# Expert down-projection of the last FFN: register-selected weight piece for the low-part matmul on the tensor engine

A Trainium2 kernel in raw Bass, reviewed for correctness before it was run.

## The reference

~~~python
import numpy as np
import jax
import jax.numpy as jnp
def _softmax(x, axis=-1):
    return jax.nn.softmax(x, axis=axis)
def _gelu(x):
    return jax.nn.gelu(x, approximate=True)
def _silu(x):
    return jax.nn.silu(x)
def _sigmoid(x):
    return jax.nn.sigmoid(x)
def _layernorm(x, axis=-1, eps=1e-05):
    m = jnp.mean(x, axis=axis, keepdims=True)
    v = jnp.var(x, axis=axis, keepdims=True)
    return (x - m) / jnp.sqrt(v + eps)
def _scatter_add(tgt, idx, src, axis=0):
    return tgt.at[idx].add(src)
def _segment_sum(src, seg, n):
    return jax.ops.segment_sum(src, seg, n)
kernel_name = 'mk_gnn_ffn_d2_gnn_r8_ccc0ea'
def setup_inputs(seed: int=0):
    np.random.seed(seed)
    _w = jnp.asarray
    def _rec_inputs():
        import jax
        import jax.numpy as jnp
        _gk = jax.random.key(seed)
        x = 0.5 + 0.2886 * jax.random.normal(jax.random.fold_in(_gk, 1), (1250, 1024), jnp.float32)
        _s = jax.random.randint(jax.random.fold_in(_gk, 2), (10000,), 0, 1250, jnp.int32)
        _d = jax.random.randint(jax.random.fold_in(_gk, 3), (10000,), 0, 1250, jnp.int32)
        _loop = jnp.arange(1250, dtype=jnp.int32)
        src = jnp.concatenate([_s, _d, _loop])
        dst = jnp.concatenate([_d, _s, _loop])
        _o = jnp.argsort(dst, stable=True)
        src = src[_o]
        dst = dst[_o]
        edge_type_8 = jax.random.randint(jax.random.fold_in(_gk, 12), (21250,), 0, 8, jnp.int32)
        edge_weight = jax.random.uniform(jax.random.fold_in(_gk, 13), (21250,), jnp.float32, 0.0, 0.999998)
        return (x, src, dst, edge_type_8, edge_weight)
    x, src, dst, edge_type_8, edge_weight = _rec_inputs()
    def _L0_gnn_setup():
        import jax, jax.numpy as jnp
        import numpy as np
        N_NODES = 6250
        N_EDGES = 100000
        IN_SIZE = 1024
        EMB = 500
        key = jax.random.key(seed)
        ks = jax.random.split(key, 9)
        x = jax.random.uniform(ks[0], (N_NODES, IN_SIZE), dtype=jnp.float32)
        edge_index = jax.random.randint(ks[1], (2, N_EDGES), 0, N_NODES, dtype=jnp.int32)
        edge_weight = jax.random.uniform(ks[2], (N_EDGES,), dtype=jnp.float32)
        s = 0.05
        wenc = jax.random.normal(ks[3], (EMB, IN_SIZE), dtype=jnp.float32) * s
        benc = jax.random.normal(ks[4], (EMB,), dtype=jnp.float32) * s
        wdec = jax.random.normal(ks[5], (IN_SIZE, EMB), dtype=jnp.float32) * s
        bdec = jax.random.normal(ks[6], (IN_SIZE,), dtype=jnp.float32) * s
        conv_weight = jax.random.normal(ks[7], (EMB, EMB), dtype=jnp.float32) * 0.1
        lin_weight = jax.random.normal(ks[8], (EMB, EMB), dtype=jnp.float32) * 0.1 + jnp.eye(EMB, dtype=jnp.float32)
        return {'x': x, 'edge_index': edge_index, 'edge_weight': edge_weight, 'wenc': wenc, 'benc': benc, 'wdec': wdec, 'bdec': bdec, 'conv_weight': conv_weight, 'lin_weight': lin_weight}
    _L0_gnn_all = _L0_gnn_setup()
    _L0_gnn_in = {k: v for k, v in _L0_gnn_all.items() if k in ('wenc', 'benc', 'wdec', 'bdec', 'conv_weight', 'lin_weight')}
    del _L0_gnn_all
    def _L0_ffn_setup():
        import jax, jax.numpy as jnp
        import numpy as np
        B, S, D, H, E, K = (4, 256, 1024, 512, 4, 2)
        key = jax.random.key(seed)
        ks = jax.random.split(key, 7)
        s1 = 1.0 / np.sqrt(D)
        s2 = 1.0 / np.sqrt(H)
        return {'x': jax.random.normal(ks[0], (B, S, D), jnp.float32), 'w1': jax.random.uniform(ks[1], (E, D, H), jnp.float32, -s1, s1), 'b1': jax.random.uniform(ks[2], (E, H), jnp.float32, -s1, s1), 'w2': jax.random.uniform(ks[3], (E, H, D), jnp.float32, -s2, s2), 'b2': jax.random.uniform(ks[4], (E, D), jnp.float32, -s2, s2), 'wr': jax.random.uniform(ks[5], (D, E), jnp.float32, -s1, s1), 'br': jax.random.uniform(ks[6], (E,), jnp.float32, -s1, s1)}
    _L0_ffn_all = _L0_ffn_setup()
    _L0_ffn_in = {k: v for k, v in _L0_ffn_all.items() if k in ('w1', 'b1', 'w2', 'b2', 'wr', 'br')}
    del _L0_ffn_all
    def _L1_gnn_setup():
        import jax, jax.numpy as jnp
        import numpy as np
        N, D, R, E = (1250, 1024, 8, 10000)
        def _rgcn(x, edge_index, edge_type, weight, root, bias):
            src, dst = (edge_index[0], edge_index[1])
            msgs = x[src]
            out = x @ root + bias
            n = x.shape[0]
            for r in range(weight.shape[0]):
                mask = (edge_type == r).astype(x.dtype)
                sums = jax.ops.segment_sum(msgs * mask[:, None], dst, num_segments=n)
                cnt = jax.ops.segment_sum(mask, dst, num_segments=n)
                mean = sums / jnp.maximum(cnt, 1.0)[:, None]
                out = out + mean @ weight[r]
            return out
        key = jax.random.key(seed)
        ks = jax.random.split(key, 8)
        s = 1.0 / np.sqrt(D)
        x = jax.random.normal(ks[0], (N, D), dtype=jnp.float32)
        edge_index = jax.random.randint(ks[1], (2, E), 0, N, dtype=jnp.int64)
        edge_type = jax.random.randint(ks[2], (E,), 0, R, dtype=jnp.int64)
        weight = jax.random.normal(ks[3], (R, D, D), dtype=jnp.float32) * s
        root = jax.random.normal(ks[4], (D, D), dtype=jnp.float32) * s
        bias = jnp.zeros((D,), dtype=jnp.float32)
        w_gate = jax.random.normal(ks[5], (2 * D, D), dtype=jnp.float32) * (1.0 / np.sqrt(2 * D))
        b_gate = jnp.zeros((D,), dtype=jnp.float32)
        return {'x': x, 'edge_index': edge_index, 'edge_type': edge_type, 'weight': weight, 'root': root, 'bias': bias, 'w_gate': w_gate, 'b_gate': b_gate}
    _L1_gnn_all = _L1_gnn_setup()
    _L1_gnn_in = {k: v for k, v in _L1_gnn_all.items() if k in ('weight', 'root', 'bias', 'w_gate', 'b_gate')}
    del _L1_gnn_all
    def _L1_ffn_setup():
        import jax, jax.numpy as jnp
        import numpy as np
        D_MODEL = 1024
        D_FF = 512
        NUM_EXPERTS = 8
        key = jax.random.key(seed)
        ks = jax.random.split(key, 8)
        scale_in = 1.0 / np.sqrt(D_MODEL)
        scale_ff = 1.0 / np.sqrt(D_FF)
        x = jax.random.normal(ks[0], (4, 256, D_MODEL), dtype=jnp.float32)
        gate_w = jax.random.uniform(ks[1], (NUM_EXPERTS, D_MODEL), jnp.float32, -scale_in, scale_in)
        gate_b = jax.random.uniform(ks[2], (NUM_EXPERTS,), jnp.float32, -scale_in, scale_in)
        expert_bias = jnp.zeros((NUM_EXPERTS,), dtype=jnp.float32)
        w1 = jax.random.uniform(ks[3], (NUM_EXPERTS, D_MODEL, D_FF), jnp.float32, -scale_in, scale_in)
        b1 = jax.random.uniform(ks[4], (NUM_EXPERTS, D_FF), jnp.float32, -scale_in, scale_in)
        w2 = jax.random.uniform(ks[5], (NUM_EXPERTS, D_FF, D_MODEL), jnp.float32, -scale_ff, scale_ff)
        b2 = jax.random.uniform(ks[6], (NUM_EXPERTS, D_MODEL), jnp.float32, -scale_ff, scale_ff)
        return {'x': x, 'gate_w': gate_w, 'gate_b': gate_b, 'expert_bias': expert_bias, 'w1': w1, 'b1': b1, 'w2': w2, 'b2': b2}
    _L1_ffn_all = _L1_ffn_setup()
    _L1_ffn_in = {k: v for k, v in _L1_ffn_all.items() if k in ('gate_w', 'gate_b', 'expert_bias', 'w1', 'b1', 'w2', 'b2')}
    del _L1_ffn_all
    return {'x': x, 'src': src, 'dst': dst, 'edge_type_8': edge_type_8, 'edge_weight': edge_weight, 'L0_gnn_wenc': _L0_gnn_in['wenc'], 'L0_gnn_benc': _L0_gnn_in['benc'], 'L0_gnn_wdec': _L0_gnn_in['wdec'], 'L0_gnn_bdec': _L0_gnn_in['bdec'], 'L0_gnn_conv_weight': _L0_gnn_in['conv_weight'], 'L0_gnn_lin_weight': _L0_gnn_in['lin_weight'], 'L0_ffn_w1': _L0_ffn_in['w1'], 'L0_ffn_b1': _L0_ffn_in['b1'], 'L0_ffn_w2': _L0_ffn_in['w2'], 'L0_ffn_b2': _L0_ffn_in['b2'], 'L0_ffn_wr': _L0_ffn_in['wr'], 'L0_ffn_br': _L0_ffn_in['br'], 'L1_gnn_weight': _L1_gnn_in['weight'], 'L1_gnn_root': _L1_gnn_in['root'], 'L1_gnn_bias': _L1_gnn_in['bias'], 'L1_gnn_w_gate': _L1_gnn_in['w_gate'], 'L1_gnn_b_gate': _L1_gnn_in['b_gate'], 'L1_ffn_gate_w': _L1_ffn_in['gate_w'], 'L1_ffn_gate_b': _L1_ffn_in['gate_b'], 'L1_ffn_expert_bias': _L1_ffn_in['expert_bias'], 'L1_ffn_w1': _L1_ffn_in['w1'], 'L1_ffn_b1': _L1_ffn_in['b1'], 'L1_ffn_w2': _L1_ffn_in['w2'], 'L1_ffn_b2': _L1_ffn_in['b2']}
def reference(x, src, dst, edge_type_8, edge_weight, L0_gnn_wenc, L0_gnn_benc, L0_gnn_wdec, L0_gnn_bdec, L0_gnn_conv_weight, L0_gnn_lin_weight, L0_ffn_w1, L0_ffn_b1, L0_ffn_w2, L0_ffn_b2, L0_ffn_wr, L0_ffn_br, L1_gnn_weight, L1_gnn_root, L1_gnn_bias, L1_gnn_w_gate, L1_gnn_b_gate, L1_ffn_gate_w, L1_ffn_gate_b, L1_ffn_expert_bias, L1_ffn_w1, L1_ffn_b1, L1_ffn_w2, L1_ffn_b2):
    import jax
    import jax.numpy as jnp
    def _L0_gnn_ref(x, edge_index, edge_weight, wenc, benc, wdec, bdec, conv_weight, lin_weight):
        import jax, jax.numpy as jnp
        import numpy as np
        N_NODES = 6250
        N_EDGES = 100000
        IN_SIZE = 1024
        EMB = 500
        h = jax.nn.sigmoid(x @ wenc.T + benc)
        h2 = h @ conv_weight
        src, dst = (edge_index[0], edge_index[1])
        msgs = h2[src] * edge_weight[:, None]
        agg = jax.ops.segment_sum(msgs, dst, num_segments=x.shape[0])
        hout = agg + h @ lin_weight.T
        p = hout @ wdec.T + bdec
        return p
    def _L0_ffn_ref(x, w1, b1, w2, b2, wr, br):
        import jax, jax.numpy as jnp
        import numpy as np
        B, S, D, H, E, K = (4, 256, 1024, 512, 4, 2)
        Bx, Sx, Dx = x.shape
        xf = x.reshape(-1, Dx)
        logits = xf @ wr + br
        topk_vals, topk_idx = jax.lax.top_k(logits, K)
        gates = jax.nn.softmax(topk_vals, axis=-1)
        h = jax.nn.gelu(jnp.einsum('nd,edh->enh', xf, w1) + b1[:, None, :], approximate=False)
        y = jnp.einsum('enh,ehd->end', h, w2) + b2[:, None, :]
        c = jnp.einsum('eh,ehd->ed', jax.nn.gelu(b1, approximate=False), w2) + b2
        c_sum = c.sum(axis=0)
        yt = jnp.transpose(y, (1, 0, 2))
        y_sel = jnp.take_along_axis(yt, topk_idx[:, :, None], axis=1)
        c_sel = c[topk_idx]
        out = jnp.einsum('nk,nkd->nd', gates, y_sel - c_sel + c_sum[None, None, :])
        return out.reshape(Bx, Sx, Dx)
    def _L1_gnn_ref(x, edge_index, edge_type, weight, root, bias, w_gate, b_gate):
        import jax, jax.numpy as jnp
        import numpy as np
        N, D, R, E = (1250, 1024, 8, 10000)
        def _rgcn(x, edge_index, edge_type, weight, root, bias):
            src, dst = (edge_index[0], edge_index[1])
            msgs = x[src]
            out = x @ root + bias
            n = x.shape[0]
            for r in range(weight.shape[0]):
                mask = (edge_type == r).astype(x.dtype)
                sums = jax.ops.segment_sum(msgs * mask[:, None], dst, num_segments=n)
                cnt = jax.ops.segment_sum(mask, dst, num_segments=n)
                mean = sums / jnp.maximum(cnt, 1.0)[:, None]
                out = out + mean @ weight[r]
            return out
        u = _rgcn(x, edge_index, edge_type, weight, root, bias)
        z = jnp.concatenate([u, x], axis=1) @ w_gate + b_gate
        h = jnp.tanh(u) * z + x * (1.0 - z)
        return h
    def _L1_ffn_ref(x, gate_w, gate_b, expert_bias, w1, b1, w2, b2):
        import jax, jax.numpy as jnp
        import numpy as np
        D_MODEL = 1024
        D_FF = 512
        NUM_EXPERTS = 8
        gate_logits = jnp.einsum('bsd,ed->bse', x, gate_w) + gate_b + expert_bias
        top_idx = jnp.argmax(gate_logits, axis=-1)
        out = jnp.zeros_like(x)
        for e in range(NUM_EXPERTS):
            mask = (top_idx == e)[..., None].astype(x.dtype)
            h = jax.nn.relu(jnp.einsum('bsd,df->bsf', x, w1[e]) + b1[e])
            y = jnp.einsum('bsf,fd->bsd', h, w2[e]) + b2[e]
            out = out + mask * y
        return out
    edge_index = jnp.stack([src, dst])
    x = x + _L0_gnn_ref(_layernorm(x, axis=-1), edge_index, edge_weight, L0_gnn_wenc, L0_gnn_benc, L0_gnn_wdec, L0_gnn_bdec, L0_gnn_conv_weight, L0_gnn_lin_weight)
    x = x + _L0_ffn_ref(_layernorm(x, axis=-1)[None], L0_ffn_w1, L0_ffn_b1, L0_ffn_w2, L0_ffn_b2, L0_ffn_wr, L0_ffn_br)[0]
    x = x + _L1_gnn_ref(_layernorm(x, axis=-1), edge_index, edge_type_8, L1_gnn_weight, L1_gnn_root, L1_gnn_bias, L1_gnn_w_gate, L1_gnn_b_gate)
    x = x + _L1_ffn_ref(_layernorm(x, axis=-1)[None], L1_ffn_gate_w, L1_ffn_gate_b, L1_ffn_expert_bias, L1_ffn_w1, L1_ffn_b1, L1_ffn_w2, L1_ffn_b2)[0]
    return x
_drawn_inputs = setup_inputs
def setup_inputs(seed=0):
    import zlib
    import numpy as np
    out = dict(_drawn_inputs(seed))
    spreads = {'L1_gnn_bias': (0.0, 0.694),
     'L1_gnn_b_gate': (0.0, 0.745),
     'L1_ffn_expert_bias': (0.0, 0.616)}
    factors = {'L0_gnn_benc': 3.094,
     'L0_gnn_bdec': 8.0,
     'L0_ffn_w1': 4.139,
     'L0_ffn_b1': 8.0,
     'L0_ffn_w2': 3.948,
     'L0_ffn_b2': 8.0,
     'L0_ffn_wr': 5.093,
     'L0_ffn_br': 22.935,
     'L1_ffn_gate_w': 3.125,
     'L1_ffn_gate_b': 8.0,
     'L1_ffn_w1': 3.697,
     'L1_ffn_b1': 34.825,
     'L1_ffn_w2': 3.104,
     'L1_ffn_b2': 30.443}
    for name, (base, spread) in spreads.items():
        noise = np.random.default_rng([zlib.crc32(name.encode()), seed]).standard_normal(out[name].shape)
        drawn = base * np.exp(spread * noise) if base else spread * noise
        out[name] = jnp.asarray(drawn.astype(out[name].dtype))
    for name, factor in factors.items():
        out[name] = (out[name] * factor).astype(out[name].dtype)
    return out
~~~

## The kernel before

This version passed the check below.

Parts that the change does not touch are left out, as marked.

~~~python
from contextlib import ExitStack
import concourse.bass as bass
import numpy as np
from concourse import mybir
F32 = mybir.dt.float32
F32R = mybir.dt.float32r
BF16 = mybir.dt.bfloat16
I32 = mybir.dt.int32
U32 = mybir.dt.uint32
ALU = mybir.AluOpType
ACT = mybir.ActivationFunctionType
AX = mybir.AxisListType
P = 128
N_NODES = 1250
D = 1024
NT = -(-N_NODES // P)
NPAD = NT * P
LAST = N_NODES - (NT - 1) * P
KD = D // P
HALF = 512
EMB = 500
EMBP = 512
EMBC = EMBP - 8
KE = EMBP // P
N_EDGES = 21250
ET = -(-N_EDGES // P)
RING = 8
RING0 = 16
BATCH = 4
SCATTERED = 47
PAIRS = (N_EDGES + NT * (2 * P - 1)) // (2 * P)
SLOTS = 2 * PAIRS
RING1 = 5
CHANGE, END = 4, 8
def slot_steps(m):
    return (5, 7) if m == 0 else (0, 2, 4, 5, 7) if m % 3 == 0 else (1, 3, 5, 7)
SLOT_AT = [sum(len(slot_steps(i)) for i in range(m)) for m in range(NT + 1)]
UNIT_SLOTS = SLOT_AT[NT] + CHANGE
assert SLOTS % RING == 0 and 4 * UNIT_SLOTS + END - CHANGE == SLOTS
REL = 8
E0 = 4
HID = 512
KH = HID // P
E1 = 8
TSLOTS = -(-((N_NODES + E1 * (P - 1)) // P) // 2) * 2
EPS = 1e-5
RELBITS = 3
ROWSHIFT = 14
NOWHERE = float((1 << 20) + P - 1)
TOKG = [(0, 512), (512, 512), (1024, 256)]
MOEG = [(7, 3), (0, 4), (4, 3)]
MOE_POS = [0, 3, 7]
SUMROW = LAST
PERMUTED = ET - SCATTERED
LIN_AT = [8 + 16 * m for m in range(NT)]
UNIT_ENC, UNIT_CONVLIN, UNIT_DEC = 0, 1, 2
SPLIT_Y = 2 * E0 * len(MOEG)
SPLIT_ROOT = SPLIT_Y + 2 * REL
SPLIT_GATE = SPLIT_ROOT + 2
SPLIT_TOP = SPLIT_GATE + 2
T_LN1 = 0
T_AGG = T_LN1 + 2 * NT
T_LN2 = T_AGG + NT
T_LN3 = T_LN2 + 2 * NT
T_U = T_LN3 + 2 * NT
T_LN4 = T_U + 2 * NT
T_SLOT = T_LN4 + 2 * NT
A_ENC = 0
A_H2 = A_ENC + KE * len(TOKG)
A_LIN = A_H2 + NT
A_UP = A_LIN + NT
A_Y = A_UP + E0 * KH * len(MOEG)
V_PRE = 0
V_DEC = 1
V_ROUTE = V_DEC + 2 * NT
V_DOWN = V_ROUTE + len(TOKG) + 1
V_ROOT = V_DOWN + E0 * 2 * NT
V_GATE0 = V_ROOT + 2 * NT
V_GATE = V_GATE0 + 2 * NT
# ... lines 80 to 82 left out
V_SLOT = V_LIST2 + 1
O_Y = NT
O_MOE = O_Y + 2 * NT * REL
RAW_Y = 16 * 3 * E0 * len(MOEG)
FREE_Y = 13 * E0 * len(MOEG)
# ... lines 88 to 91 left out
def build(nc, a, out):
    ctx = ExitStack()
    with ctx:
        def sb(name, shape, dt=F32):
            return ctx.enter_context(nc.sbuf_tensor(name, shape, dt))
        def sem(name):
            return ctx.enter_context(nc.semaphore(name))
        def dram(name, shape):
            return nc.dram_tensor(name, shape, F32, kind="Internal").ap()
# ... lines 101 to 117 left out
        X = place("X", "x", [P, NT, D])
        XT = place("XT", "xt", [P, KD, NPAD])
        U = place("U", "u", [P, NT * D])
        W = place("W", "w", [P, 2, 8 * HALF])
        room = place("room", "room", [P, 4, D])
        rows_h2 = XT[:].rearrange("p k n -> p (k n)")[:, 0:RING0 * EMBP].rearrange("p (b n) -> p b n", n=EMBP)
        XN = place("XN", "xn", [P, 2, D])
        OS = place("OS", "os", [P, 4, HALF])
# ... lines 126 to 236 left out
        slot_exp = sb("slot_exp", [P, TSLOTS], I32)
        slot_new = sb("slot_new", [P, TSLOTS], I32)
        slot_tmp = sb("slot_tmp", [P, TSLOTS])
        b_dec = place("b_dec", "os", [P, D])[:]
# ... lines 241 to 252 left out
        tok_hh = [place(f"tok_hh{b}", "u", [P, KH, P], F32R, skip=n * D) for b, n in enumerate((5, 9))]
        tok_hl = [place(f"tok_hl{b}", "u", [P, KH, P], F32R, skip=n * D + HID) for b, n in enumerate((5, 9))]
        tok_b1 = U[:, 6 * D:7 * D].rearrange("p (b n) -> p b n", b=2)
        tok_b2 = U[:, 7 * D:9 * D].rearrange("p (b n) -> p b n", b=2)
        tok_w1h, tok_w1l = (place(f"tok_w1{x}", "xt", [P, KD, HID], F32R, skip=i * 8 * HALF) for i, x in enumerate("hl"))
        tok_w2h, tok_w2l = (place(f"tok_w2{x}", "w", [P, 2 * KH, HALF], F32R, skip=i * 8 * HALF) for i, x in enumerate("hl"))
        tok_raw1 = [place("tok_raw1_0", "room", [P, KD, HID]), place("tok_raw1_1", "x", [P, KD, HID])]
        tok_raw2 = [[place(f"tok_raw2_0{h}", "x", [P, KH, HALF], skip=(8 + 4 * h) * HALF) for h in range(2)],
# ... lines 261 to 264 left out
        pairs = [ctx.enter_context(nc.psum_tensor(f"pair{i}", [P, D], F32)) for i in range(4)]
# ... lines 266 to 334 left out
        def rows_of(m):
            return P if m < NT - 1 else LAST
        def os_uses(k, n):
            return (n - k + 3) // 4
        @block.sync
        def _(sp):
# ... lines 341 to 343 left out
            for i in range(2):
                lo, hi = (0, 4) if i == 0 else (4, NT - 1)
                sp.dma_start(X[:, lo:hi, :], tiles[:, lo:hi, :]).then_inc(x_in[i], 16)
            sp.wait_ge(pad_zero, 1)
# ... lines 348 to 375 left out
            with sp.Fori(0, E0) as e:
                for g in range(len(MOEG)):
                    i = len(MOEG) * e + g
                    sp.wait_ge(wl_ready, 16 * i + 1)
                    src = a["L0_ffn_w1"][bass.ds(e, 1), :, :].rearrange("e (k p) n -> p (e k) n", p=P)
                    sp.dma_start(raw[:], src).then_inc(raw_in, 16)
                    sp.wait_ge(wl_ready, 16 * i + 9)
                    for h in range(2):
                        src = a["L0_ffn_w2"][bass.ds(e, 1), :, h * HALF:(h + 1) * HALF].rearrange("e (k p) n -> p (e k) n", p=P)
                        sp.dma_start(raw[:, h * KH:(h + 1) * KH, :], src).then_inc(raw_in, 16)
            def relation(r, h):
                src = a["L1_gnn_weight"][bass.ds(r, 1), :, h * HALF:(h + 1) * HALF]
                sp.dma_start(raw[:], src.rearrange("r (k p) n -> p (r k) n", p=P)).then_inc(raw_in, 16)
            sp.wait_ge(wl_ready, 8 * SPLIT_Y + 1)
# ... lines 390 to 450 left out
            def slot_words(s):
                at = slice(s, s + 1) if isinstance(s, int) else bass.ds(s, 1)
                return (sp.value_load(slot_exp[0:1, at], min_val=0, max_val=E1 - 1),
                        sp.value_load(slot_new[0:1, at], min_val=0, max_val=1))
            def load_w1(e, new, b):
                weights(new, [(tok_raw1[b][:], a["L1_ffn_w1"][bass.ds(e, 1), :, :].rearrange("e (k p) n -> p (e k) n", p=P))], tok_w1_in[b])
            def load_w2(e, new, b):
                weights(new, [(tok_raw2[b][h][:], a["L1_ffn_w2"][bass.ds(e, 1), :, h * HALF:(h + 1) * HALF].rearrange("e (k p) n -> p (e k) n", p=P))
                              for h in range(2)], tok_w2_in[b])
            def load_b1(e, b):
                sp.dma_start(tok_b1[:, b, :], a["L1_ffn_b1"][bass.ds(e, 1), :].rearrange("e n -> (e n)").partition_broadcast(P)).then_inc(tok_b1_in[b], 16)
            def load_b2(e, b):
                sp.dma_start(tok_b2[:, b, :], a["L1_ffn_b2"][bass.ds(e, 1), :].rearrange("e n -> (e n)").partition_broadcast(P)).then_inc(tok_b2_in[b], 16)
            sp.wait_ge(mixed_ready, NT)
            sp.dma_start(tok_raw1[0][:], a["L1_ffn_w1"][0].rearrange("(k p) n -> p k n", p=P)).then_inc(tok_w1_in[0], 16)
# ... lines 466 to 491 left out
        def _(pool):
# ... lines 493 to 510 left out
            for n, t in enumerate(range(ET - SCATTERED, ET)):
                if n:
                    pool.wait_ge(perm_done, n * (PERMUTED - 8) // SCATTERED)
                pool.indirect_dma_start(list_dram, bass.IndirectOffsetOnAxis(ap=e_at[:, t:t + 1], axis=0),
                                        e_rec[:, t, :], None).then_inc(scattered, 16)
            pool.wait_ge(list_ready, 1)
            for k in range(4):
                pool.wait_ge(os_out[k], 16 * os_uses(k, NT))
            for s in range(SLOTS):
                if s >= RING0:
                    pool.wait_ge(slot_summed, s + 1)
                pool.indirect_dma_start(rows_h2[:, s % RING0, :], None, h2_dram,
                                        bass.IndirectOffsetOnAxis(ap=l_src[:, s:s + 1], axis=0)
                                        ).then_inc(rows_in[s % RING0], 16)
            pool.wait_ge(inv_stored, 16)
            pool.wait_ge(a_full, A_Y + 1)
            inv_rows = inv_dram.rearrange("n (r o) -> (n r) o", o=1)
            with pool.Fori(0, SLOTS // RING) as i:
                pool.tensor_copy(at_ring[:, 0, :], l_inv_at[:, bass.ds(RING * i, RING)]).then_inc(at_ready, 1)
                pool.wait_ge(at_ready, i + 1)
                pool.sem_inc(issued, 1)
                for k in range(RING):
                    pool.indirect_dma_start(inv_ring[:, k:k + 1], None, inv_rows,
                                            bass.IndirectOffsetOnAxis(ap=at_ring[:, 0, k:k + 1], axis=0)
                                            ).then_inc(inv_in, 16)
                pool.wait_ge(inv_in, 16 * RING * (i + 1))
                pool.sem_inc(issued, 1)
                pool.tensor_copy(l_inv[:, bass.ds(RING * i, RING)], inv_ring[:, :]).then_inc(inv_kept, 1)
                pool.wait_ge(inv_kept, i + 1)
                pool.sem_inc(issued, 1)
# ... lines 541 to 551 left out
            for s in range(SLOTS):
                if s >= RING1:
                    pool.wait_ge(slot_summed, RING0 + SLOTS + s - RING1 + 1)
                pool.indirect_dma_start(rows_y[s % RING1][:], None, y_rows,
                                        bass.IndirectOffsetOnAxis(ap=l_row8[:, s:s + 1], axis=0)
                                        ).then_inc(y_in[s % RING1], 16)
            pool.wait_ge(tok_list_ready, 1)
            pool.wait_ge(xn_stored, 16 * NT)
            pool.wait_ge(x4_stored, 16 * NT)
            def gather(dst, table, s, arrived):
                pool.indirect_dma_start(dst, None, table, bass.IndirectOffsetOnAxis(ap=tok_list[:, s:s + 1], axis=0)
                                        ).then_inc(arrived, 16)
            def scatter(s):
                pool.wait_ge(tok_out_ready, 2 * s + 4)
                pool.indirect_dma_start(out, bass.IndirectOffsetOnAxis(ap=tok_put[:, s:s + 1], axis=0), tok_out[s % 2][:], None,
                                        bounds_check=N_NODES - 1, oob_is_err=False).then_inc(out_done[s % 2], 16)
            for s in range(4):
# ... lines 569 to 588 left out
        def _(pe):
# ... lines 590 to 595 left out
            def transpose4(n, blocks):
                pe.wait_ge(t_read, n - 1) if not isinstance(n, int) or n >= 2 else None
                for j, blk in enumerate(blocks):
                    last = nc.tensor.transpose(t_bank[t_slot(n)][:, j * P:(j + 1) * P], blk, ident[:])
# ... lines 600 to 602 left out
            def transpose_x(base):
                for m in range(NT):
                    pe.wait_ge(xn_ready, (base_ln[base]) * NT + m + 1)
                    row = last_rows[m] if base == T_LN4 else XN[:, m % 2, :]
                    for j in range(2):
                        transpose4(base + 2 * m + j, [row[:, (4 * j + q) * P:(4 * j + q + 1) * P] for q in range(4)])
# ... lines 609 to 694 left out
            def expert(e, sum_constants=False):
                for g, (m0, tiles) in enumerate(MOEG):
# ... lines 697 to 711 left out
                    for m in range(tiles):
                        rows = slice(m * P, (m + 1) * P)
                        for h in range(2):
# ... lines 715 to 717 left out
                            for k in range(KH):
                                piece = h * KH + k
                                if m == 0:
                                    pe.wait_ge(wl_ready, 16 * i + (8 + piece + 2))
                                    if h == 0:
                                        pe.wait_ge(hidden_ready, KH * i + (k + 1))
                                mm(o, hh[:, k, rows], wh[:, piece, :], start=(k == 0), stop=False)
                                mm(o, hl[:, k, rows], wh[:, piece, :], start=False, stop=False)
                                last = mm(o, hh[:, k, rows], wl[:, piece, :], start=False, stop=(k == KH - 1))
                                if m == tiles - 1 and k < KH - 1:
                                    last.then_inc(w_free, 1)
# ... lines 729 to 758 left out
            def sum_slot(s):
# ... lines 760 to 764 left out
                if halved(s):
# ... lines 766 to 771 left out
                    for h in range(2):
                        cols = slice(h * HALF, (h + 1) * HALF)
                        done = mm(o[:, cols], hot_s, low[:, cols], start=False, stop=last)
                else:
                    pe.wait_ge(hot_inv_ready, s // 6 + 1)
                    pe.wait_ge(y_in[s % RING1], 16 * (s // RING1 + 1))
# ... lines 778 to 782 left out
            for j in range(4):
                for m in range(NT):
# ... lines 785 to 787 left out
                    for k in range(KD):
# ... lines 789 to 791 left out
                        mm(o, xl[:, k, cols], wh[:, k, :], start=False, stop=False)
                        last = mm(o, xh[:, k, cols], wl[:, k, :], start=False, stop=(k == KD - 1))
                        if k == KD - 1:
                            last.then_inc(v_full, 1)
                        elif m == NT - 1:
                            last.then_inc(w_free, 1)
                        if k in slot_steps(m):
                            sum_slot(UNIT_SLOTS * j + SLOT_AT[m] + slot_steps(m).index(k))
                for s in range(CHANGE if j < 3 else END):
                    sum_slot(UNIT_SLOTS * j + SLOT_AT[NT] + s)
            pe.wait_ge(agg_ready, 2)
            def transpose_u(m):
                for j in range(2):
                    transpose4(T_U + 2 * m + j, [u_rows[:, m, (4 * j + q) * P:(4 * j + q + 1) * P] for q in range(4)])
            transpose_u(0)
            for m in range(NT):
                if m + 1 < NT:
                    transpose_u(m + 1)
                pe.wait_ge(t_read, T_U + 2 * m + 2)
                for h in range(2):
                    q = V_GATE + 2 * m + h
                    pe.wait_ge(v_read, q - 1)
                    for k in range(KD):
                        if m == 0:
                            pe.wait_ge(gate_l_ready, 8 * h + k + 1)
                        o = v_bank[q % 2]
                        mm(o, uh[:, m % 2, k, :], gate_h[h][:, k, :], start=(k == 0), stop=False)
                        mm(o, ul[:, m % 2, k, :], gate_h[h][:, k, :], start=False, stop=False)
                        last = mm(o, uh[:, m % 2, k, :], gate_l[h][:, k, :], start=False, stop=(k == KD - 1))
                    last.then_inc(v_full, 1)
            pe.wait_ge(consts_in, 16 * 8)
            for m in range(NT + 1):
                if m < NT:
                    pe.wait_ge(xn_ready, 3 * NT + m + 1)
                    for j in range(2):
                        transpose4(T_LN4 + 2 * m + j, [last_rows[m][:, (4 * j + q) * P:(4 * j + q + 1) * P] for q in range(4)])
                for g, (lo, cnt) in enumerate(TOKG):
                    if (lo + cnt) // P == m:
                        pe.wait_ge(t_read, T_LN4 + 2 * m)
                        pe.wait_ge(v_read, V_ROUTE2 + g - 1)
                        for k in range(KD):
                            last = mm(v_bank[(V_ROUTE2 + g) % 2][0:E1, 0:cnt], w_route2[:, k, :], XT[:, k, lo:lo + cnt],
                                      start=(k == 0), stop=(k == KD - 1))
                        last.then_inc(v_full, 1)
            pe.wait_ge(v_read, V_ROUTE2 + len(TOKG))
            for m in range(NT):
                last = nc.tensor.transpose(v_bank[(V_ROUTE2 + len(TOKG)) % 2][:, m * 8:m * 8 + E1], score_rows2[0:E1, m * P:(m + 1) * P], ident[0:E1, 0:E1])
            last.then_inc(v_full, 1)
            pe.wait_ge(counts_ready, 2)
            pe.wait_ge(v_read, V_PRE2 - 1)
            b = v_bank[V_PRE2 % 2]
            mm(b[:, 0:E1], before[:], pre[:, 1, 0:E1], start=True, stop=True)
            mm(b[:, 16:16 + E1], ones[:], pre[:, 1, 0:E1], start=True, stop=True).then_inc(v_full, 1)
            pe.wait_ge(tok_perm_ready, 1)
            pe.wait_ge(v_read, V_LIST2 - 1)
            for t in range(NT):
                last = mm(v_bank[V_LIST2 % 2][:, 0:TSLOTS], tok_perm_lane[:, t, :], tok_perm_val[:, t, :],
                          start=(t == 0), stop=(t == NT - 1))
            last.then_inc(v_full, 1)
            def transpose_rows(s):
                pe.wait_ge(tok_rows_in[s % 4], 16 * (s // 4 + 1))
                for j in range(2):
                    for q in range(4):
                        last = nc.tensor.transpose(tx_bank[j][:, q * P:(q + 1) * P], tok_rows[s % 4][:, (4 * j + q) * P:(4 * j + q + 1) * P], ident[:])
                    last.then_inc(tx_full, 1)
            def up(s, b):
                pe.wait_ge(tx_read, 2 * s + 2)
                o = up_bank[b]
                for k in range(KD):
                    pe.wait_ge(tok_w1l_ready, 8 * s + (k + 2))
                    mm(o, tok_xh[:, k, :], tok_w1h[:, k, :], start=(k == 0), stop=False)
                    mm(o, tok_xl[:, k, :], tok_w1h[:, k, :], start=False, stop=False)
                    last = mm(o, tok_xh[:, k, :], tok_w1l[:, k, :], start=False, stop=(k == KD - 1))
                last.then_inc(up_full, 1)
            def transpose_h(s, first=False):
                pe.wait_ge(tok_h_ready, s + 1)
                if not first:
                    pe.wait_ge(tok_hl_ready, s)
                for q in range(KH):
                    last = nc.tensor.transpose(th_bank[:, q * P:(q + 1) * P], tok_h[:, q * P:(q + 1) * P], ident[:])
                last.then_inc(th_full, 1)
            def down(s, b):
                pe.wait_ge(tok_hl_ready, s + 1)
                for h in range(2):
                    pe.wait_ge(tok_out_ready, 2 * s + h + 1)
                    o = down_bank[h]
                    for k in range(KH):
                        piece = h * KH + k
                        pe.wait_ge(tok_w2l_ready, 8 * s + (piece + 2))
                        mm(o, tok_hh[b][:, k, :], tok_w2h[:, piece, :], start=(k == 0), stop=False)
                        mm(o, tok_hl[b][:, k, :], tok_w2h[:, piece, :], start=False, stop=False)
                        last = mm(o, tok_hh[b][:, k, :], tok_w2l[:, piece, :], start=False, stop=(k == KH - 1))
                    last.then_inc(down_full, 1)
            pe.wait_ge(t_read, T_SLOT)
            pe.wait_ge(tok_list_ready, 1)
            transpose_rows(0)
            for s in range(TSLOTS):
                up(s, s % 2)
                if s + 1 < TSLOTS:
                    transpose_rows(s + 1)
                transpose_h(s, first=(s == 0))
                if s > 0:
                    down(s - 1, (s - 1) % 2)
            down(TSLOTS - 1, (TSLOTS - 1) % 2)
        @block.scalar
        def _(act):
            def copy(dst, src, func=ACT.Copy, **kw):
                return nc.scalar.activation(dst, src, func, **kw)
            def take_xT(base):
                for m in range(NT):
                    for j in range(2):
                        n = base + 2 * m + j
                        act.wait_ge(t_full, n + 1)
                        copy(XT[:, 4 * j:4 * j + 4, m * P:(m + 1) * P],
                             t_bank[n % 2][:].rearrange("p (q n) -> p q n", q=4)).then_inc(t_read, 1)
            def roots(n):
                act.wait_ge(stats_ready, n)
                nc.scalar.activation(std[:], mv[:, :, 1], ACT.Sqrt, bias=eps[:]).then_inc(std_ready, 1)
            roots(1)
            take_xT(T_LN1)
            act.wait_ge(consts_in, 16 * 8)
            for g, (lo, n) in enumerate(TOKG):
                for c in range(KE):
                    q = A_ENC + g * KE + c
                    act.wait_ge(a_full, q + 1)
                    nc.scalar.activation(hT[:, c, lo:lo + n], a_bank[q % 2][:, 0:n], ACT.Sigmoid,
                                         bias=b_enc[:, c:c + 1]).then_inc(a_read, 1)
            for m in range(NT):
                q, k = A_H2 + m, m % 4
                act.wait_ge(a_full, q + 1)
                if m >= 4:
                    act.wait_ge(os_out[k], 16 * (m // 4))
                copy(OS[:, k, :], a_bank[q % 2][:]).then_inc(a_read, 1)
                act.wait_ge(a_read, q + 1)
                act.dma_start(h2_dram[m * P:(m + 1) * P, :], OS[:, k, :]).then_inc(os_out[k], 16)
            for s in range(SLOTS):
                if s % BATCH == 0:
                    act.wait_ge(hot1_ready, s // BATCH + 1)
                copy(hot[:, s % RING, :], hot1[:, s % RING, :], scale=l_w[:, s:s + 1]).then_inc(hot_ready, 1)
            act.wait_ge(inv_ready, 1)
            act.dma_start(inv_dram.rearrange("(m p) r -> p m r", p=P), count[:]).then_inc(inv_stored, 16)
            for m in range(NT):
                n = T_AGG + m
                act.wait_ge(t_full, n + 1)
                copy(hT[:, :, m * P:(m + 1) * P], t_bank[n % 2][:].rearrange("p (q n) -> p q n", q=4)).then_inc(t_read, 1)
            def take_high(base):
                for n in range(base, base + 2 * NT):
                    m, j = divmod(n - base, 2)
                    act.wait_ge(t_full, n + 1)
                    copy(xh[:, 4 * j:4 * j + 4, m * P:(m + 1) * P],
                         t_bank[n % 2][:].rearrange("p (q n) -> p q n", q=4)).then_inc(xh_ready, 1)
            def piece_h(k):
                copy(wh[:, k, :], raw[:, k, :]).then_inc(wh_ready, 1)
            roots(2)
            take_high(T_LN2)
            nc.scalar.activation(g_up[:], b_up[:], ACT.Gelu).then_inc(gelu_b_ready, 1)
            act.wait_ge(exp_in, 1)
            nc.scalar.activation(gsm[:, 1, :], gsm[:, 0, :], ACT.Exp).then_inc(exp_ready, 1)
            act.wait_ge(v_full, V_ROUTE)
            act.wait_ge(raw_in, 16)
            for k in range(KD):
                piece_h(k)
            with act.Fori(0, E0) as e:
                for g, (m0, tiles) in enumerate(MOEG):
                    i = len(MOEG) * e + g
                    for c in range(KH):
                        if c == KH - 1:
                            act.wait_ge(raw_in, 48 * i + 48)
                            for k in range(KD - 1):
                                act.wait_ge(w_free, 13 * i + (k + 1))
                                piece_h(k)
                        act.wait_ge(a_full, KH * i + (A_UP + c + 1))
                        act.sem_inc(act_turn, 1)
                        nc.scalar.activation(h_raw[:, c, 0:tiles * P], a_bank[(A_UP + c) % 2][:, 0:tiles * P], ACT.Gelu,
                                             bias=b_up[:, bass.ds(KH * e + c, 1)]).then_inc(a_read, 1)
                    piece_h(KD - 1)
                    act.wait_ge(raw_in, 48 * i + 64)
                    for k in range(KD):
                        h, k4 = divmod(k, KH)
                        if k4 < KH - 1:
                            act.wait_ge(w_free, 13 * i + (7 + h * (KH - 1) + k4 + 1))
                        else:
                            act.wait_ge(v_full, 2 * NT * e + (V_DOWN + 2 * (MOE_POS[g] + tiles - 1) + h + 1))
                        piece_h(k)
            roots(3)
            take_high(T_LN3)
            def split_h(u, full, group):
                act.wait_ge(raw_in, 16 * u + (RAW_Y + 16))
                for k in range(KD):
                    if k < KD - 1:
                        act.wait_ge(w_free, 7 * u + (FREE_Y - 7 + k + 1))
                    else:
                        act.wait_ge(full, group)
                    piece_h(k)
            with act.Fori(0, REL) as r:
                for h in range(2):
                    for m in range(NT):
# ... lines 989 to 996 left out
                        act.wait_ge(a_read, 2 * NT * r + (A_Y + j + 1))
                        act.dma_start(y_dram[m * P:(m + 1) * P, bass.ds(r, 1), h * HALF:(h + 1) * HALF],
                                      OS[:, k:k + 1, :]).then_inc(os_out[k], 16)
            act.wait_ge(inv_listed, 1)
# ... lines 1001 to 1031 left out
            for m in range(NT):
                act.wait_ge(xn_ready, 3 * NT + m + 1)
                act.dma_start(xn_dram[m * P:(m + 1) * P, :], last_rows[m]).then_inc(xn_stored, 16)
                for j in range(2):
                    n = T_LN4 + 2 * m + j
                    act.wait_ge(t_full, n + 1)
                    copy(XT[:, 4 * j:4 * j + 4, m * P:(m + 1) * P],
                         t_bank[n % 2][:].rearrange("p (q n) -> p q n", q=4)).then_inc(t_read, 1)
            new_regs = [act.alloc_register(f"act_new{k}") for k in range(2)]
            def new_experts(s):
                at = slice(s, s + 2) if isinstance(s, int) else bass.ds(s, 2)
                act.reg_load(new_regs, slot_new[0:1, at])
                return [act.snap(r, min_val=0, max_val=1) for r in new_regs]
            def rows_high(s):
                for j in range(2):
# ... lines 1047 to 1054 left out
            def w2_high(b):
                for k in range(2 * KH):
                    copy(tok_w2h[:, k, :], tok_raw2[b][k // KH][:, k % KH, :]).then_inc(tok_w2h_ready, 1)
            def if_new(new, work, b, ready):
                act.sem_inc(act_turn, 1)
# ... lines 1060 to 1076 left out
            with act.Fori(0, TSLOTS // 2 - 1) as i:
                for b in (1, 0):
# ... lines 1079 to 1082 left out
                    if_new(next_new, w1_high, 1 - b, tok_w1h_ready)
                    act.wait_ge(tok_w2_in[b], 32 * i + (32 if b else 64))
                    act.wait_ge(down_full, 4 * i + 2 * (2 - b))
                    if_new(new, w2_high, b, tok_w2h_ready)
            last_s = TSLOTS - 1
            act.reg_load(new_regs[0:1], slot_new[0:1, last_s:last_s + 1])
            new = act.snap(new_regs[0], min_val=0, max_val=1)
            hidden_high(last_s, 1)
            act.wait_ge(tok_w2_in[1], 32 * (TSLOTS // 2))
# ... lines 1092 to 1094 left out
        def _(dve):
# ... lines 1096 to 1114 left out
            def normalise(n, base, kept=False, split=False):
                dve.wait_ge(std_ready, n)
                link(v.reciprocal(rstd[:], std[:]))
                for m in range(NT):
                    if m >= 2 and not kept:
                        dve.wait_ge(t_full, base + 2 * m - 2)
                    row = last_rows[m] if kept else XN[:, m % 2, :]
                    v.tensor_scalar(row, X[:, m, :], mv[:, m, 0:1], rstd[:, m:m + 1],
                                    ALU.subtract, ALU.mult).then_inc(xn_ready, 1)
# ... lines 1124 to 1206 left out
            def permute(t, k, first=False):
                if not first:
                    dve.wait_ge(perm_done, t - 3)
                col = (lambda ap: ap[:, t:t + 1]) if isinstance(t, int) else (lambda ap: ap[:, bass.ds(t, 1)])
                v.tensor_scalar(perm_lane[:, k, :], perm_iota[:, 0:P], col(e_lane), None, ALU.is_equal)
                v.tensor_scalar(perm_val[:, k, 0:SLOTS], perm_iota, col(e_slot), col(e_pack), ALU.is_equal, ALU.mult)
# ... lines 1213 to 1230 left out
            def make_hots(lo):
# ... lines 1232 to 1238 left out
                v.tensor_tensor(hot1[:, ks, :], iota(P), wide(col(l_row), P), ALU.is_equal).then_inc(hot1_ready, 1)
            tile_regs = [dve.alloc_register(f"tile{k}") for k in range(BATCH)]
            def add_slots(lo):
                regs = [tile_regs[s % BATCH] for s in range(lo, lo + BATCH)]
                dve.reg_load(regs, l_tile[0:1, lo:lo + BATCH])
                tiles = [dve.snap(r, min_val=0, max_val=NT - 1) for r in regs]
                for s, t in zip(range(lo, lo + BATCH), tiles):
                    dve.wait_ge(slot_summed, RING0 + s + 1)
                    if s > 0:
                        dve.wait_ge(slot_added, s)
                    v.tensor_tensor(agg[:, bass.ds(t, 1), :], sum_bank[s % 4][:].rearrange("p (o n) -> p o n", o=1),
                                    agg[:, bass.ds(t, 1), :], ALU.add).then_inc(slot_added, 1)
            dve.wait_ge(t_read, T_LN1 + 2 * NT)
            link(v.tensor_copy(sum_iota, iota_free[:, 0:P]))
# ... lines 1253 to 1321 left out
            def expert(e, final=False):
                def column(ap, at):
                    return ap[:, at:at + 1] if final else ap[:, bass.ds(at, 1)]
                def finish(m):
                    for h in range(2):
# ... lines 1327 to 1380 left out
            with dve.Fori(0, REL) as r:
                for h in range(2):
                    split_l(2 * r + (SPLIT_Y + h + 1))
            pair_regs = [dve.alloc_register(f"pair_tile{k}") for k in range(BATCH)]
            def pair_tiles(lo):
                dve.reg_load(pair_regs, l_tile[0:1, lo:lo + BATCH])
                return [dve.snap(r, min_val=0, max_val=NT - 1) for r in pair_regs[0::2]]
            def serve(s):
                if s % BATCH == 0:
# ... lines 1390 to 1395 left out
                if halved(s):
                    n = halved_before(s)
                    dve.wait_ge(high_ready, n + 1)
                    v.scalar_tensor_tensor(low_y[s % RING1][:], rows_y[s % RING1][:], l_inv[:, s:s + 1],
                                           high_y[n % 3][:].bitcast(F32), ALU.mult, ALU.subtract).then_inc(low_ready, 1)
                else:
                    if s >= 6:
                        dve.wait_ge(slot_summed, RING0 + SLOTS + s - 5)
                    v.tensor_scalar(hot_inv[:], iota_free[:, 0:P], l_row[:, s:s + 1], l_inv[:, s:s + 1],
                                    ALU.is_equal, ALU.mult).then_inc(hot_inv_ready, 1)
            def add_pair(p, tile, evicted):
                dve.wait_ge(slot_summed, RING0 + SLOTS + 2 * p + 2)
                dve.wait_ge(slot_added, SLOTS + p)
                dve.wait_ge(v_read, V_ROOT + evicted)
                v.tensor_tensor(u_rows[:, bass.ds(tile, 1), :], sum_pair[p % 3][:].rearrange("p (o n) -> p o n", o=1),
                                u_rows[:, bass.ds(tile, 1), :], ALU.add).then_inc(slot_added, 1)
            def evict(q, added):
                j, m = divmod(q, NT)
# ... lines 1414 to 1416 left out
                if j < 2:
                    dve.wait_ge(slot_added, SLOTS + added)
                    v.tensor_tensor(u_rows[:, m, cols], o[:], u_rows[:, m, cols], ALU.add).then_inc(v_read, 1)
                else:
                    n = q - 2 * NT
                    if n >= 2:
                        dve.wait_ge(gate0_out[n % 2], 16 * (n // 2))
                    v.tensor_tensor(OS[:, n % 2, :], o[:], b_gate[:, cols], ALU.add).then_inc(v_read, 1)
            AHEAD = 3
# ... lines 1426 to 1440 left out
            for j in range(4):
                for m in range(NT):
                    for i in range(len(slot_steps(m))):
                        s = UNIT_SLOTS * j + SLOT_AT[m] + i
                        step(s, j * NT + m - (i < 1 and m > 0))
                        if i == 0 and m > 0:
                            evict(j * NT + m - 1, s // 2)
                for i in range(CHANGE if j < 3 else END):
                    s = UNIT_SLOTS * j + SLOT_AT[NT] + i
                    step(s, (j + 1) * NT - (i < 1))
# ... lines 1451 to 1523 left out
            link(v.tensor_copy(slot_exp[:], slot_tmp[:]))
            v.memset(slot_new[:, 0:1], 1)
            link(v.tensor_tensor(slot_new[:, 1:TSLOTS], slot_exp[:, 1:TSLOTS], slot_exp[:, 0:TSLOTS - 1], ALU.not_equal))
            v.sem_inc(slot_exp_ready, 1)
            v.sem_inc(tok_out_ready, 2)
# ... lines 1529 to 1547 left out
            v.sem_inc(tok_list_ready, 1)
            dve_news = [dve.alloc_register(f"dve_new{k}") for k in range(2)]
            def new_experts(s):
                at = slice(s, s + 2) if isinstance(s, int) else bass.ds(s, 2)
                dve.reg_load(dve_news, slot_new[0:1, at])
                return [dve.snap(r, min_val=0, max_val=1) for r in dve_news]
            def rows_low(s):
                for j in range(2):
# ... lines 1556 to 1563 left out
            def hidden_low(s, b):
                dve.wait_ge(tok_hh_ready, s + 1)
                v.scalar_tensor_tensor(tok_hl[b][:, :, :], th_bank[:].rearrange("p (q n) -> p q n", q=4), 0.0,
                                       tok_hh[b][:, :, :].bitcast(F32), ALU.max, ALU.subtract).then_inc(tok_hl_ready, 1)
            def w1_low(s, b):
# ... lines 1569 to 1572 left out
            def w2_low(s, b):
                for k in range(2 * KH):
                    dve.wait_ge(tok_w2h_ready, 8 * s + (k + 1))
                    v.tensor_tensor(tok_w2l[:, k, :], tok_raw2[b][k // KH][:, k % KH, :], tok_w2h[:, k, :].bitcast(F32),
                                    ALU.subtract).then_inc(tok_w2l_ready, 1)
            def if_new(new, work, s, b, ready):
# ... lines 1579 to 1597 left out
            with dve.Fori(0, TSLOTS // 2 - 1) as i:
                for b in (1, 0):
                    s = 2 * i + (2 - b)
                    new, next_new = new_experts(s)
                    hidden_rows(s, i if b else i + 1, b)
                    rows_low(s + 1)
                    hidden_low(s, b)
# ... lines 1605 to 1607 left out
            last_s = TSLOTS - 1
            dve.reg_load(dve_news[0:1], slot_new[0:1, last_s:last_s + 1])
            new = dve.snap(dve_news[0], min_val=0, max_val=1)
            hidden_rows(last_s, TSLOTS // 2 - 1, 1)
            hidden_low(last_s, 1)
# ... lines 1613 to 1615 left out
def kernel(**inputs):
# ... lines 1617 to 1635 left out
    aps = {k: nc.dram_tensor(f"in_{k}", v.shape, mybir.dt.from_np(v.dtype), kind="ExternalInput").ap() for k, v in arrays.items()}
    out = nc.dram_tensor("out", (N_NODES, D), F32, kind="ExternalOutput").ap()
# ... lines 1638 to 1641 left out
~~~

## The change

In the last layer's token-slot loop, the down-projection multiplies split hidden rows by split expert weights in three fp32r matmuls per weight piece. This version addresses the high-weight operand of the second matmul through a tensor-engine register instead of a fixed index. The register is loaded from `slot_new[0:1, 0:1]` once per `down` call. It is bounded to 0..1 and added to `piece - 1`, so that the first slot's "new expert" flag of 1 selects the same piece as before.

~~~diff
--- before.py
+++ after.py
@@ -878,13 +878,19 @@
                     for k in range(KH):
                         piece = h * KH + k
                         pe.wait_ge(tok_w2l_ready, 8 * s + (piece + 2))
                         mm(o, tok_hh[b][:, k, :], tok_w2h[:, piece, :], start=(k == 0), stop=False)
-                        mm(o, tok_hl[b][:, k, :], tok_w2h[:, piece, :], start=False, stop=False)
+                        if piece == 0:
+                            breg = pe_regs[0]
+                            pe.reg_load([breg], slot_new[0:1, 0:1])
+                            r = pe.snap(breg, min_val=0, max_val=1)
+                        pick = tok_w2h[:, bass.ds(r + (piece - 1), 1), :].rearrange("p o n -> p (o n)") if piece else tok_w2h[:, piece, :]
+                        mm(o, tok_hl[b][:, k, :], pick, start=False, stop=False)
                         last = mm(o, tok_hh[b][:, k, :], tok_w2l[:, piece, :], start=False, stop=(k == KH - 1))
                     last.then_inc(down_full, 1)
             pe.wait_ge(t_read, T_SLOT)
             pe.wait_ge(tok_list_ready, 1)
+            pe_regs = [pe.alloc_register("pe_new")]
             transpose_rows(0)
             for s in range(TSLOTS):
                 up(s, s % 2)
                 if s + 1 < TSLOTS:
~~~

## The check

The check is the build for the chip, then a run in the instruction-level simulator with its race detector on. The run must end, and the outputs must be finite and agree with the reference within bounds. The ways it can end:

A. it passes
B. a data race: two accesses to the same memory (SBUF, PSUM or DRAM) that nothing orders, a PSUM bank conflict among them
C. a semaphore race: a wait that different increments can meet, or an increment or clear that is not ordered with a wait and can change what the wait sees
D. deadlock or hang: instructions wait on each other for ever, whether the build finds the cycle, the simulator stops, or the run times out
E. NaN or inf turns up in an output or on the way
F. wrong values: finite, but they differ from the reference by more than the check allows
G. a read of memory that was never written or still holds another tile's data, or an access out of bounds
H. the build refuses the kernel: no space, an operand or instruction that the hardware rules do not allow, or a check of the builder such as low-precision accumulation
I. the chip stops the program with an error

## The review, before the run

**Value of the index.** DVE writes column 0 with `v.memset(slot_new[:, 0:1], 1)`. The following `tensor_tensor` writes only `slot_new[:, 1:TSLOTS]`, so column 0 stays 1. `slot_new` comes from `sb(...)` rather than `place(...)`, so it shares no bytes with another buffer, and no later write to it is visible. PE always loads column 0, never column `s`, so `r` is 1 in every call. `r + (piece - 1)` is then `piece` for pieces 1 to 7, and piece 0 keeps the static slice. The arithmetic is unchanged.

**Bounds and shape.** With `r` in 0..1, piece 1 spans indices 0..1 and piece 7 spans 6..7, inside the 8 pieces of `tok_w2h`. The slice is `[P, 1, 512]`. Merging the size-1 dimension gives `[P, 512]`, the shape and F32R dtype of the old operand.

**Ordering of the flag read.** The write is on DVE and the read is a PE `reg_load`. DVE runs the memset, then a linked `tensor_tensor`, then later `v.sem_inc(tok_list_ready, 1)`. PE runs `pe.wait_ge(tok_list_ready, 1)` before the first `down`. The memset has no link of its own, but the linked instruction behind it on the same in-order engine finishes later. ACT and DVE also carry `new_experts` with an integer-slot branch over the same array, behind the same producer.

**`tok_w2h`, read after write.** ACT writes each piece and raises `tok_w2h_ready`. DVE waits `8 * s + (k + 1)`, writes `tok_w2l` and raises `tok_w2l_ready`. PE waits `8 * s + (piece + 2)` before the three matmuls. That covers `piece` and every earlier one, so a checker that charges the read with both candidates, `piece - 1` and `piece`, finds both ordered.

A checker charging the whole tensor is also nearly satisfied. Before `down(s - 1)`, PE passes `transpose_h(s)`, which waits `tok_h_ready >= s + 1`. In the visible loop DVE calls `hidden_rows` for slot `s` only after the previous trip. The low weights of slot `s - 1` appear to belong to that trip, although those DVE lines are elided. Only the final `down(TSLOTS - 1)` lacks this cover. There a whole-tensor view could see ACT still writing later pieces, if the last of the 18 slots began a new expert. The declared range of two pieces makes that view unlikely.

**`tok_w2h`, write after read.** ACT waits `down_full >= 4 * i + 2 * (2 - b)`, which is `2 * s` for `s = 2 * i + 2 - b`. All reads of `down(s - 1)` are therefore finished. `last.then_inc(down_full, 1)` still sits on the last matmul of each half. The Trainium skill's "TensorE: Matmul & The Clock Gate" says matmuls finish in program order, so the altered middle matmul finishes before it.

**Semaphore counts.** No increment or wait was added or removed. `down_full` still gets two per slot. The last wait on `tok_w2l_ready` is 8·17 + 9 = 145, as before. No new wait cycle exists, since a register load blocks on no other engine.

**PSUM.** The bank and the `start`/`stop` flags are the same. The register operations fall inside an open accumulation group but write no PSUM. The Trainium skill's "PSUM — Partial Sum Buffer" ties accumulation state to TensorE instructions that write PSUM.

**Register handling.** `pe_regs` is assigned before the first call to `down`, so the closure resolves. The register is reloaded and snapped 18 times. DVE does the same with `tile_regs` over 184 slots in `add_slots`, so repeated snaps and `bass.ds` expressions do not exhaust registers there. Seven small index expressions per call are modest.

**Least trust.** The place to trust least is the build of an fp32r matmul whose moving operand has a register offset, with `reg_load` on PE. The visible code shows `reg_load` only on ACT and DVE. Nothing shown forbids it on PE.

Chances: A 87%, B 4%, C 1%, D 1%, E 0.5%, F 1.5%, G 1%, H 3.5%, I 0.5%.

Forecast: A

## The result

The version passed the check.

## An earlier try

An earlier version of this change read memory that it had not written, or went out of bounds:

~~~text
RuntimeError: Attempt to read data for sbuf tensor W_52 (id: 10) accessed memory that's potentially conflicting with
  - tok_w2l_117 (line 117, 
~~~

From that version to this one:

~~~diff
--- before.py
+++ after.py
@@ -850,47 +850,47 @@
             last.then_inc(v_full, 1)
             def transpose_rows(s):
                 pe.wait_ge(tok_rows_in[s % 4], 16 * (s // 4 + 1))
                 for j in range(2):
                     for q in range(4):
                         last = nc.tensor.transpose(tx_bank[j][:, q * P:(q + 1) * P], tok_rows[s % 4][:, (4 * j + q) * P:(4 * j + q + 1) * P], ident[:])
                     last.then_inc(tx_full, 1)
             def up(s, b):
                 pe.wait_ge(tx_read, 2 * s + 2)
-                (breg,) = pe_regs
-                pe.reg_load([breg], slot_new[0:1, 0:1])
-                r = pe.snap(breg, min_val=0, max_val=1)
-                w1 = W[:].rearrange("p b (k n) -> p (b k) n", n=HID)
                 o = up_bank[b]
                 for k in range(KD):
                     pe.wait_ge(tok_w1l_ready, 8 * s + (k + 2))
                     mm(o, tok_xh[:, k, :], tok_w1h[:, k, :], start=(k == 0), stop=False)
                     mm(o, tok_xl[:, k, :], tok_w1h[:, k, :], start=False, stop=False)
                     last = mm(o, tok_xh[:, k, :], tok_w1l[:, k, :], start=False, stop=(k == KD - 1))
-                    mm(banks[7], ident[:], W[:, bass.ds(r, 1), k * HID:(k + 1) * HID].rearrange("p o n -> p (o n)"), start=(k == 0), stop=(k == KD - 1))
                 last.then_inc(up_full, 1)
             def transpose_h(s, first=False):
                 pe.wait_ge(tok_h_ready, s + 1)
                 if not first:
                     pe.wait_ge(tok_hl_ready, s)
                 for q in range(KH):
                     last = nc.tensor.transpose(th_bank[:, q * P:(q + 1) * P], tok_h[:, q * P:(q + 1) * P], ident[:])
                 last.then_inc(th_full, 1)
             def down(s, b):
                 pe.wait_ge(tok_hl_ready, s + 1)
                 for h in range(2):
                     pe.wait_ge(tok_out_ready, 2 * s + h + 1)
                     o = down_bank[h]
                     for k in range(KH):
                         piece = h * KH + k
                         pe.wait_ge(tok_w2l_ready, 8 * s + (piece + 2))
                         mm(o, tok_hh[b][:, k, :], tok_w2h[:, piece, :], start=(k == 0), stop=False)
-                        mm(o, tok_hl[b][:, k, :], tok_w2h[:, piece, :], start=False, stop=False)
+                        if piece == 0:
+                            breg = pe_regs[0]
+                            pe.reg_load([breg], slot_new[0:1, 0:1])
+                            r = pe.snap(breg, min_val=0, max_val=1)
+                        pick = tok_w2h[:, bass.ds(r + (piece - 1), 1), :].rearrange("p o n -> p (o n)") if piece else tok_w2h[:, piece, :]
+                        mm(o, tok_hl[b][:, k, :], pick, start=False, stop=False)
                         last = mm(o, tok_hh[b][:, k, :], tok_w2l[:, piece, :], start=False, stop=(k == KH - 1))
                     last.then_inc(down_full, 1)
             pe.wait_ge(t_read, T_SLOT)
             pe.wait_ge(tok_list_ready, 1)
             pe_regs = [pe.alloc_register("pe_new")]
             transpose_rows(0)
             for s in range(TSLOTS):
                 up(s, s % 2)
                 if s + 1 < TSLOTS:
~~~

## Which parts matter

Each of these was run through the same check:

- the change without its part at lines 882 to 882 (from `mm(o, tok_hl[b][:, k, :], tok_w2h[:, piece, :], start=False, stop=Fals`) of the kernel before: passed the check

## Why

**The selected piece.** DVE writes the flag with `v.memset(slot_new[:, 0:1], 1)`, and the next instruction writes only `slot_new[:, 1:TSLOTS]`. PE always loads `slot_new[0:1, 0:1]`, so `r` is 1 in every call of `down`. Then `bass.ds(r + (piece - 1), 1)` picks `piece` for pieces 1 to 7, and piece 0 keeps its fixed slice. The load sits under `if piece == 0`, ahead of every use, so pieces 1 to 7 of both halves share one `r`. The three products are those of the kernel before.

Loading column `s` instead would read `piece - 1` at any slot whose flag is 0, which gives wrong values (not run).

**The range.** The snap declares 0..1, so piece 1 can name indices 0 and 1, and piece 7 can name 6 and 7. All lie within the eight pieces of `tok_w2h`.

A slip to `r + piece` would put piece 7 at index 8. `tok_w2h` and `tok_w2l` are placed on `"w"` with `skip=i * 8 * HALF`, so index 8 would be the first piece of `tok_w2l` (not run). Leaving piece 0 unguarded would put index -1 in the declared range (not run).

**Write before read.** ACT writes a high piece and raises `tok_w2h_ready`. DVE waits on that in `w2_low` and raises `tok_w2l_ready`. PE waits `8 * s + (piece + 2)` before the three matmuls, which covers `piece` and every earlier piece. Both candidates of the declared range are therefore ordered, whether the check uses the actual address or the range. With `r + piece` the candidate `piece + 1` would have no such wait.

**Read before the next write.** In ACT's loop the wait `4 * i + 2 * (2 - b)` comes before `if_new(new, w2_high, b, tok_w2h_ready)`. It asks for 2 when `i` is 0 and `b` is 1, which is both halves of `down(0)`. The increment stays on the last matmul of each half, behind the changed one. By the Trainium skill's "TensorE: Matmul & The Clock Gate", matmuls complete in program order.

**The flag itself.** DVE reaches `v.sem_inc(tok_list_ready, 1)` after the writes to `slot_new`. PE passes `pe.wait_ge(tok_list_ready, 1)` before its first `down`.

**The earlier try.** That version also selected with a register bounded to 0..1, but it read `W[:, bass.ds(r, 1), ...]` inside `up`. The second half of `W` is the memory of `tok_w2l`, and `r` of 1 picks that half. The read was refused as one of memory potentially conflicting with `tok_w2l_117`. In addition, `up` waits on `tok_w1l_ready` and on no semaphore of the w2 weights.

The passing version reads through `tok_w2h`, the handle ACT writes, in the place where the weight waits already stand. PE's `reg_load`, the snap and the bounds are common to both versions, so the refusal does not come from them alone. The handle and the place differ, and the earlier try also added a matmul of its own into `banks[7]`, which the passing version does not have.

**The part left out.** Without the change at line 882 only the unused `pe_regs` allocation remains, and that passed. It shows that the allocation is harmless and nothing more.

**Not settled.** The tool text is cut off, so it may have named more than one tensor. No run shows whether the race detector charges the actual address or the declared range. The branch bodies of `if_new` and the end of the last slot's lines on ACT are left out above.

## On a chip

The simulator pass does not show how the chip treats a matmul operand whose start is held in a register. The Trainium skill's "SBUF — State Buffer" says that a register-held start address is not checked for alignment by the ISA assert or the compiler back end. By the code each piece is 512 four-byte elements, so every selectable start keeps its alignment; for `reg_load` on the tensor engine of a chip, nothing is shown.

## The review in hindsight

The forecast of A was right. The step that decided it was working out the index with its actual value: "PE always loads column 0, never column `s`, so `r` is 1 in every call." It then tested the declared range as well: "a checker that charges the read with both candidates, `piece - 1` and `piece`, finds both ordered." Together these close the wrong-value case and, for a detector that charges either the actual address or the declared range, the race between the weight writes and this read. For a detector that charges the whole tensor, the review left the last `down` open.

The doubt it kept, `reg_load` and a register-offset fp32r operand on PE, was a fair place for the remaining risk. The pass closes it for the build and the simulator.

## What to carry to other kernels

When a fixed index becomes a register expression, work it out with the value the register really holds, then test every index its declared bounds allow against the tensor's extent and against the waits before the read. A wait that counts pieces in order covers the writes of earlier pieces, so an offset that looks back is ordered after them, and one that looks ahead is not covered by that wait. For an offset that looks back, check as well that the earlier piece has not yet been released to its next writer. Read aliased memory through the handle that its present writer uses, and behind a wait that covers its writes: a read through `W` inside `up` was refused, while a read through `tok_w2h` behind the waits of `down` passed.
